# A change to a kernel

A Trainium2 kernel in raw Bass. Each change is traced through the code before it is run; then its result is given, and at the end why.

## The reference

~~~python
import numpy as np
import jax
import jax.numpy as jnp
def _softmax(x, axis=-1):
    return jax.nn.softmax(x, axis=axis)
def _gelu(x):
    return jax.nn.gelu(x, approximate=True)
def _silu(x):
    return jax.nn.silu(x)
def _sigmoid(x):
    return jax.nn.sigmoid(x)
def _layernorm(x, axis=-1, eps=1e-05):
    m = jnp.mean(x, axis=axis, keepdims=True)
    v = jnp.var(x, axis=axis, keepdims=True)
    return (x - m) / jnp.sqrt(v + eps)
def _scatter_add(tgt, idx, src, axis=0):
    return tgt.at[idx].add(src)
def _segment_sum(src, seg, n):
    return jax.ops.segment_sum(src, seg, n)
kernel_name = 'mk_adj_preln_d1_adj_r2_e39c36'
def setup_inputs(seed: int=0):
    np.random.seed(seed)
    _w = jnp.asarray
    def _rec_inputs():
        import jax
        import jax.numpy as jnp
        _gk = jax.random.key(seed)
        x = -0.0005207 + 1.001 * jax.random.normal(jax.random.fold_in(_gk, 1), (4096, 128), jnp.float32)
        _w = (1.0 + jnp.arange(4096, dtype=jnp.float32)) ** (-0.5)
        _w = _w / _w.mean()
        _pij = jnp.clip(0.00390625 * _w[:, None] * _w[None, :], 0.0, 1.0)
        _a = jax.random.uniform(jax.random.fold_in(_gk, 2), (4096, 4096)) < _pij
        adj = _a.astype(jnp.int32)
        return (x, adj)
    x, adj = _rec_inputs()
    def _L0_gnn_setup():
        import jax, jax.numpy as jnp
        import numpy as np
        ALPHA = 0.2
        NEG_INF = -9000000000000000.0
        key = jax.random.key(seed)
        k1, k2, k3, k4 = jax.random.split(key, 4)
        N, F_in, F_out = (4096, 128, 128)
        x = jax.random.normal(k1, (N, F_in), dtype=jnp.float32)
        adj = jax.random.randint(k2, (N, N), 0, 2, dtype=jnp.int32)
        W = jax.random.normal(k3, (F_in, F_out), dtype=jnp.float32) * (1.0 / np.sqrt(F_in))
        a = jax.random.normal(k4, (2 * F_out, 1), dtype=jnp.float32) * 0.05
        return {'x': x, 'adj': adj, 'W': W, 'a': a}
    _L0_gnn_all = _L0_gnn_setup()
    _L0_gnn_in = {k: v for k, v in _L0_gnn_all.items() if k in ('W', 'a')}
    del _L0_gnn_all
    return {'x': x, 'adj': adj, 'L0_gnn_W': _L0_gnn_in['W'], 'L0_gnn_a': _L0_gnn_in['a']}
def reference(x, adj, L0_gnn_W, L0_gnn_a):
    import jax
    import jax.numpy as jnp
    def _L0_gnn_ref(x, adj, W, a):
        import jax, jax.numpy as jnp
        import numpy as np
        ALPHA = 0.2
        NEG_INF = -9000000000000000.0
        h = x @ W
        F_out = h.shape[1]
        a1 = a[:F_out, 0]
        a2 = a[F_out:, 0]
        s1 = h @ a1
        s2 = h @ a2
        e = jax.nn.leaky_relu(s1[:, None] + s2[None, :], negative_slope=ALPHA)
        scores = jnp.where(adj > 0, e, NEG_INF)
        attention = jax.nn.softmax(scores, axis=1)
        h_prime = attention @ h
        return jax.nn.elu(h_prime)
    h = jnp.maximum(_layernorm(x, axis=-1), 0.0)
    x = x + _L0_gnn_ref(h, adj, L0_gnn_W, L0_gnn_a)
    return x
_drawn_inputs = setup_inputs
def setup_inputs(seed=0):
    import zlib
    import numpy as np
    out = dict(_drawn_inputs(seed))
    spreads = {}
    factors = {}
    for name, (base, spread) in spreads.items():
        noise = np.random.default_rng([zlib.crc32(name.encode()), seed]).standard_normal(out[name].shape)
        drawn = base * np.exp(spread * noise) if base else spread * noise
        out[name] = jnp.asarray(drawn.astype(out[name].dtype))
    for name, factor in factors.items():
        out[name] = (out[name] * factor).astype(out[name].dtype)
    return out
~~~

## The kernel

This version passes the check below.

~~~python
import concourse.bass as bass
from concourse import mybir
from contextlib import ExitStack
def gat_kernel(nc: bass.Bass, x: bass.AP, adj: bass.AP, adjT: bass.AP, W: bass.AP, wT: bass.AP, a: bass.AP,
               out: bass.AP):
    import math
    fp32 = mybir.dt.float32
    fp16 = mybir.dt.float16
    bf16 = mybir.dt.bfloat16
    i32 = mybir.dt.int32
    ALU = mybir.AluOpType
    ACT = mybir.ActivationFunctionType
    AX = mybir.AxisListType
    P = 128
    N, F = x.shape
    T = N // P
    GT = 4
    G = T // GT
    CHUNK = (1, 1, 2, 2, 2)
    C = len(CHUNK)
    UNITS = ((0, 1), (1, 2), (2, 4), (4, 6), (6, 7), (7, 8))
    ST = 8
    S = T // ST
    SC = ST * P
    SH = SC // 2
    HB = ST // 2
    QB = ST // 4
    R = 16
    MR = 8
    WR = 8
    XN = 4
    D = F + 1
    S1, NS2, H0, H1 = 0, 1, 2, F + 2
    HC = F + 2
    HW = F + 3
    EPS = 1e-5
    SLOPE = 0.2
    NEG = -9000000000000000.0
    LIFT = 2.0 ** 96
    LOGTOP = 11 * math.log(2.0)
    LOGSCALE = 10 * math.log(2.0)
    TRUNC = 1.0 - 2.0 ** -11
    FP16_TOP = 65000.0
    GB = 2
    GB0 = 4
    LAST = 4
    WARM = 24
    EARLY = 4
    COPY_AT, ELU_AT, ADD_AT, OUT_AT = 5, (9, 11, 13, 15), 2, 20
    TINY = 2.0 ** -76
    MEAN = 2.0 ** -4
    TINY_BLOCK = T - LAST - 1
    SMAX = 3.75
    RUNNING = math.log(2.0)
    NORM2_MAX, NORM2_MIN = 7.5, 2.0 ** -8
    x_v = x.rearrange("(p t) f -> p t f", p=P)
    out_v = out.rearrange("(p t) f -> p t f", p=P)
    adj_v = adj.rearrange("(p t) n -> t p n", p=P)
    ctx = ExitStack()
    with ctx:
        def sb(name, shape, dt=fp32):
            return ctx.enter_context(nc.sbuf_tensor(name, shape, dt))
        def sem(name):
            return ctx.enter_context(nc.semaphore(name))
        xs = sb("xs", [P, T, F])
        xm = sb("xm", [P, ST, F])
        ww = sb("ww", [P, HC])
        wT_sb = sb("wT_sb", [P, F])
        a_sb = sb("a_sb", [P, 2])
        ident = sb("ident", [P, P])
        bst = sb("bst", [P, T, 6])
        mv = sb("mv", [P, T, 2])
        logv = sb("logv", [P, T])
        rstd = sb("rstd", [P, T])
        shift = sb("shift", [P, T])
        ysum = sb("ysum", [P, G + 1])
        square = sb("square", [P, P])
        mean_rows = sb("mean_rows", [64, D], fp16)
        tiny = sb("tiny", [64, P], bf16)
        hs = sb("hs", [P, T, HW])
        norm2 = sb("norm2", [P, 1])
        low = sb("low", [P, 1])
        runmin = sb("runmin", [P, 1])
        bias_v = sb("bias_v", [P, 1])
        ext = sb("ext", [P, 3])
        viol = sb("viol", [P, 6])
        flag = sb("flag", [P, 1], i32)
        cqf = sb("cqf", [P, T, 2])
        cqp = sb("cqp", [P, T, 2])
        vf = sb("vf", [P, T])
        cp = sb("cp", [P, N])
        gs = sb("gs", [P, T, 2 * D], fp16)
        ring = sb("ring", [P, R, SC], i32)
        mask = sb("mask", [P, MR, SC], bf16)
        w = sb("w", [P, WR, SC])
        xn = w[:, WR - 3:WR - 1, :].rearrange("p b (g k f) -> p (b g) k f", g=2, k=GT)
        yT = w[:, WR - 1, :].rearrange("p (g n) -> p g n", g=2)
        acc = sb("acc", [P, ST, D])
        rt = sb("rt", [P, ST])
        res = sb("res", [P, ST, F])
        en = sb("en", [P, ST, F])
        c_rows = en[0:T - ST, 0, :]
        scratch = nc.dram_tensor("c_scratch", [T - ST, P], fp32)
        row_adj = ring[:, 0:4, :].rearrange("p k n -> p (k n)")
        scores = w[:, 0:4, :].rearrange("p b n -> p (b n)")
        penalty = ring[:, 4:8, :].rearrange("p k n -> p (k n)").bitcast(fp32)
        scores_t = scores.rearrange("p (q t) -> p t q", t=T)
        s2_bc = cp[:, :]
        s2_bc_t = cp[:, :].rearrange("p (q t) -> p t q", t=T)
        late = w[:, WR - 1, :]
        probs_T = late[:, 0:GT * P]
        g_hp = late[:, 512:512 + F]
        g_en = late[:, 512 + F:512 + 2 * F]
        g_res = late[:, 512 + 2 * F:512 + 3 * F]
        g_cols = late[:, 512 + 3 * F:512 + 3 * F + 4]
        neg_max, den = g_cols[:, 0:1], g_cols[:, 1:2]
        ps = ctx.enter_context(nc.psum_tensor("ps", [P, 8, 512], fp32))
        cqp16 = cqp[:, :, :].bitcast(fp16).rearrange("p t (c h) -> p t c h", h=2)
        w16 = [w[:, k, :].bitcast(fp16).rearrange("p (n h) -> p n h", h=2) for k in range(WR)]
        x_in = [sem(f"x_in{c}") for c in range(C)]
        a_in = sem("a_in")
        w_in = sem("w_in")
        adj_in = [sem(f"adj_in{k}") for k in range(R)]
        out_done = sem("out_done")
        last_out = sem("last_out")
        ident_zero = sem("ident_zero")
        ident_ready = sem("ident_ready")
        consts_ready = sem("consts_ready")
        wa_mm = sem("wa_mm")
        ww_ready = sem("ww_ready")
        norm_ready = sem("norm_ready")
        stats_step = sem("stats_step")
        var_ready = sem("var_ready")
        log_ready = sem("log_ready")
        rstd_ready = sem("rstd_ready")
        shift_ready = sem("shift_ready")
        xn_pool = sem("xn_pool")
        xn_dve = sem("xn_dve")
        xT_ready = sem("xT_ready")
        yT_ready = sem("yT_ready")
        h_mm = sem("h_mm")
        h_act = sem("h_act")
        h_dve = sem("h_dve")
        ysum_ready = sem("ysum_ready")
        mean_mm = sem("mean_mm")
        mean_hi = sem("mean_hi")
        mean_ready = sem("mean_ready")
        low_ready = sem("low_ready")
        low_turned = sem("low_turned")
        bias_ready = sem("bias_ready")
        dve_step = sem("dve_step")
        viol_ready = sem("viol_ready")
        viol_turned = sem("viol_turned")
        flag_ready = sem("flag_ready")
        cq_exp = sem("cq_exp")
        cq_hi = sem("cq_hi")
        cq_ready = sem("cq_ready")
        v_ready = sem("v_ready")
        c_turned = sem("c_turned")
        c_copied = sem("c_copied")
        rows_turned = sem("rows_turned")
        rows_ready = sem("rows_ready")
        rows_out = sem("rows_out")
        c_in = sem("c_in")
        g_hi = sem("g_hi")
        g_lo = sem("g_lo")
        mask_ready = sem("mask_ready")
        w_ready = sem("w_ready")
        mask_half = sem("mask_half")
        w_half = sem("w_half")
        w_used = sem("w_used")
        acc_done = sem("acc_done")
        hi_copied = sem("hi_copied")
        acc_ready = sem("acc_ready")
        rt_ready = sem("rt_ready")
        exp_ready = sem("exp_ready")
        relu_ready = sem("relu_ready")
        elu_ready = sem("elu_ready")
        en_free = sem("en_free")
        acc_free = sem("acc_free")
        xm_ready = sem("xm_ready")
        last_relu = sem("last_relu")
        relu_x = sem("relu_x")
        last_res = sem("last_res")
        gen_col = sem("gen_col")
        gen_row = sem("gen_row")
        gen_s2 = sem("gen_s2")
        gen_adj = sem("gen_adj")
        gen_step = sem("gen_step")
        gen_scores = sem("gen_scores")
        gen_probs = sem("gen_probs")
        gen_turned = sem("gen_turned")
        gen_copied = sem("gen_copied")
        gen_num = sem("gen_num")
        gen_min = sem("gen_min")
        gen_exp = sem("gen_exp")
        gen_res = sem("gen_res")
        gen_out = sem("gen_out")
        DVE_TILES = [1, 1, 1, 1, 1, 1, 1, 3]
        H_DVE = (6,)
        H_ACT = tuple(g for g in range(G) if g not in H_DVE)
        RUN_GROUPS = G // 2
        block = ctx.enter_context(nc.Block())
        def unit_of(g):
            return [a <= g < b for a, b in UNITS].index(True)
        def h_tiles(g):
            v = ps[:, 2 + 2 * (g % 2):4 + 2 * (g % 2), :].rearrange("p b (k c) -> p (b k) c", k=2)
            return hs[:, g * GT:(g + 1) * GT, 0:HC], v[:, :, 0:HC]
        def wait_h(eng, n):
            if any(g < n for g in H_ACT):
                eng.wait_ge(h_act, len([g for g in H_ACT if g < n]))
            if any(g < n for g in H_DVE):
                eng.wait_ge(h_dve, len([g for g in H_DVE if g < n]))
        def chosen(eng):
            eng.wait_ge(flag_ready, 1)
            return eng.value_load(flag[0:1, 0:1], min_val=0, max_val=1)
        @block.sync
        def _(sp):
            at = 0
            for c in range(C):
                b = slice(at * GT, (at + CHUNK[c]) * GT)
                sp.dma_start(xs[:, b, :], x_v[:, b, :]).then_inc(x_in[c], 16)
                at += CHUNK[c]
            for k in range(R):
                sp.dma_start(ring[:, k, :], adjT[k]).then_inc(adj_in[k], 16)
            with sp.Fori(1, S * T // R) as r:
                for k in range(R):
                    sp.wait_ge(mask_ready, r * R + (k - R + 1))
                    sp.dma_start(ring[:, k, :], adjT[r * R + k]).then_inc(adj_in[k], 16)
            for half in range(2):
                sp.wait_ge(last_res, 2 * half + 2)
                t = (S - 1) * ST + half * HB
                sp.dma_start(out_v[:, t:t + HB, :], res[:, half * HB:(half + 1) * HB, :]).then_inc(last_out, 16)
            general = chosen(sp)
            sp.wait_ge(last_out, 32)
            with sp.If(general == 1):
                sp.wait_ge(mask_ready, S * T)
                sp.dma_start(row_adj, adj_v[0]).then_inc(gen_adj, 16)
                with sp.Fori(1, T) as t:
                    sp.wait_ge(gen_scores, t)
                    sp.dma_start(row_adj, adj_v[t]).then_inc(gen_adj, 16)
        @block.gpsimd
        def _(pool):
            nc.gpsimd.memset(ident[:, :], 0.0).then_inc(ident_zero, 1)
            pool.wait_ge(ident_zero, 1)
            nc.gpsimd.affine_select(out=ident[:, :], in_=ident[:, :], compare_op=ALU.not_equal, fill=1.0,
                                    base=0, pattern=[[-1, P]], channel_multiplier=1).then_inc(ident_ready, 1)
            nc.gpsimd.memset(mean_rows[:, F:D], N * MEAN / 2)
            nc.gpsimd.memset(tiny[:, :], TINY / 32)
            nc.gpsimd.memset(hs[:, :, H1:HW], 1.0).then_inc(consts_ready, 1)
            nc.gpsimd.memset(acc[:, :, F], 1.0).then_inc(acc_free, 1)
            for g in range(G):
                pool.wait_ge(shift_ready, unit_of(g) + 1)
                if g >= XN:
                    pool.wait_ge(xT_ready, g - XN + 1)
                for k in range(GT - DVE_TILES[g]):
                    t = g * GT + k
                    last = nc.gpsimd.tensor_scalar(xn[:, g % XN, k, :], xs[:, t, :], rstd[:, t:t + 1],
                                                   shift[:, t:t + 1], ALU.mult, ALU.add)
                last.then_inc(xn_pool, 1)
            pool.wait_ge(rows_ready, 1)
            pool.dma_start(scratch[:, :], c_rows).then_inc(rows_out, 16)
            pool.wait_ge(rows_out, 16)
            pool.dma_start(cp[:, SC:N], scratch[:, :].rearrange("t q -> (t q)").partition_broadcast(P)).then_inc(c_in, 16)
            with pool.Fori(0, S - 1) as s:
                pool.wait_ge(elu_ready, s + 1)
                nc.gpsimd.tensor_tensor(res[:, :, :], en[:, :, :], xs[:, bass.ds(s * ST, ST), :],
                                        ALU.add).then_inc(en_free, 1)
                pool.wait_ge(en_free, s + 1)
                pool.dma_start(out_v[:, bass.ds((s + 1) * ST - ST, ST), :], res[:, :, :]).then_inc(out_done, 16)
                pool.wait_ge(out_done, s * 16 + 16)
            pool.wait_ge(xm_ready, 1)
            for k in range(4):
                b = slice(k * QB, (k + 1) * QB)
                pool.wait_ge(last_relu, k + 1)
                nc.gpsimd.tensor_tensor(res[:, b, :], res[:, b, :], xm[:, b, :], ALU.add).then_inc(relu_x, 1)
            general = chosen(pool)
            with pool.If(general == 1):
                pool.wait_ge(last_out, 32)
                with pool.Fori(0, T) as t:
                    pool.wait_ge(gen_res, t + 1)
                    pool.dma_start(out_v[:, bass.ds(t, 1), :], g_res.unsqueeze(1)).then_inc(gen_out, 16)
                pool.wait_ge(gen_out, 16 * T)
        @block.tensor
        def _(pe):
            def turn(g):
                pe.wait_ge(xn_pool, g + 1)
                pe.wait_ge(xn_dve, g + 1)
                if g >= 2:
                    pe.wait_ge(yT_ready, g - 1)
                for k in range(GT):
                    last = nc.tensor.transpose(ps[:, g % 2, k * P:(k + 1) * P], xn[:, g % XN, k, :], ident[:, :])
                last.then_inc(xT_ready, 1)
            def c_wide(n):
                for k in range(GT):
                    last = nc.tensor.transpose(ps[:, 6 + n, k * P:(k + 1) * P],
                                               cqp[:, n * GT + k, 0:1].to_broadcast([P, P]), ident[:, :])
                last.then_inc(c_turned, 1)
            pe.wait_ge(ident_ready, 1)
            for k in range(WARM):
                nc.tensor.transpose(ps[:, 7, 0:P], ident[:, :], ident[:, :])
            pe.wait_ge(w_in, 32)
            pe.wait_ge(a_in, 16)
            nc.tensor.matmul(ps[:, 7, 0:2], wT_sb[:, :], a_sb[:, :], start=True, stop=True).then_inc(wa_mm, 1)
            turn(0)
            pe.wait_ge(ww_ready, 1)
            for g in range(G):
                if g + 1 < G:
                    turn(g + 1)
                pe.wait_ge(yT_ready, g + 1)
                if g >= 2:
                    wait_h(pe, g - 1)
                for k in range(GT):
                    last = nc.tensor.matmul(ps[:, 2 + 2 * (g % 2) + k // 2, (k % 2) * 256:(k % 2) * 256 + HC],
                                            yT[:, g % 2, k * P:(k + 1) * P], ww[:, :], start=True, stop=True)
                last.then_inc(h_mm, 1)
                if g == 2:
                    pe.wait_ge(cq_ready, 1)
                    c_wide(0)
                    c_wide(1)
                if g == 5:
                    pe.wait_ge(low_ready, 1)
                    pe.wait_ge(c_copied, 1)
                    nc.tensor.transpose(ps[:, 6, 0:P], low[:, :].to_broadcast([P, P]), ident[:, :]).then_inc(low_turned, 1)
            def products(s, first, jb, banks):
                if banks[0] == 0:
                    if first:
                        pe.wait_ge(g_lo, jb + 1)
                    if first and jb == TINY_BLOCK:
                        pe.wait_ge(mean_ready, 1)
                    if jb == T - 1:
                        pe.wait_ge(w_half, s + 1)
                    else:
                        pe.wait_ge(w_ready, s * T + (jb + 1))
                if banks[0] == HB and jb == T - 1:
                    pe.wait_ge(w_ready, s * T + T)
                for i in banks:
                    hi = w16[jb % WR][:, i * P:(i + 1) * P, 1]
                    lo = w16[jb % WR][:, i * P:(i + 1) * P, 0]
                    nc.tensor.matmul(ps[:, i, 0:2 * D], hi, gs[:, jb, :], start=(jb == 0), stop=False)
                    if jb == TINY_BLOCK:
                        nc.tensor.matmul(ps[:, i, 0:D], tiny[:, :], mean_rows[:, :], start=False, stop=False)
                    last = nc.tensor.matmul(ps[:, i, 0:D], lo, gs[:, jb, 0:D], start=False, stop=(jb == T - 1))
                if jb == T - 1:
                    last.then_inc(acc_done, 1)
                elif banks[-1] == ST - 1:
                    last.then_inc(w_used, 1)
            def quarters(s, first):
                for quarter in range(4):
                    for jb in range(T - LAST, T):
                        products(s, first, jb, range(quarter * QB, (quarter + 1) * QB))
            pe.wait_ge(c_copied, 2)
            pe.wait_ge(consts_ready, 1)
            wait_h(pe, G - 1)
            for jb in range(GB):
                products(0, True, jb, range(0, HB))
            pe.wait_ge(ysum_ready, 1)
            pe.wait_ge(bias_ready, 1)
            nc.tensor.matmul(ps[:, 6, 0:F], square[:, :], ww[:, H0:H1], start=True, stop=True).then_inc(mean_mm, 1)
            pe.wait_ge(cq_ready, 2)
            nc.tensor.transpose(ps[0:T - ST, 7, 0:P], cqp[:, ST:T, 0], ident[:, :]).then_inc(rows_turned, 1)
            for jb in range(GB, GB0):
                products(0, True, jb, range(0, HB))
            wait_h(pe, G)
            for jb in range(GB0):
                products(0, True, jb, range(HB, HB + 2))
            pe.wait_ge(mean_ready, 1)
            pe.wait_ge(rows_ready, 1)
            for jb in range(GB0):
                products(0, True, jb, range(HB + 2, ST))
            for jb in range(GB0, T - LAST, GB):
                for half in range(2):
                    for k in range(GB):
                        products(0, True, jb + k, range(half * HB, (half + 1) * HB))
            quarters(0, True)
            with pe.Fori(1, S) as s:
                for jb in range(0, T - LAST, GB):
                    for half in range(2):
                        if jb == 0:
                            pe.wait_ge(acc_ready, (s - 1) * 2 + (half + 1))
                        for k in range(GB):
                            products(s, False, jb + k, range(half * HB, (half + 1) * HB))
                quarters(s, False)
            pe.wait_ge(viol_ready, 1)
            pe.wait_ge(acc_ready, (S - 1) * 2 + 1)
            nc.tensor.transpose(ps[0:1, 0, 0:P], viol[:, 0:1], ident[:, :]).then_inc(viol_turned, 1)
            general = chosen(pe)
            with pe.If(general == 1):
                pe.wait_ge(acc_ready, (S - 1) * 2 + 4)
                pe.wait_ge(exp_ready, S - 1 + 4)
                with pe.Fori(0, T) as t:
                    pe.wait_ge(gen_col, t + 1)
                    nc.tensor.matmul(ps[:, 0, 0:P], square[:, :], ident[:, :], start=True, stop=True).then_inc(gen_row, 1)
                with pe.Fori(0, T) as t:
                    pe.wait_ge(gen_probs, t + 1)
                    for g in range(G):
                        for k in range(GT):
                            last = nc.tensor.transpose(ps[:, 0, k * P:(k + 1) * P], scores_t[:, g * GT + k, :],
                                                       ident[:, :])
                        last.then_inc(gen_turned, 1)
                        pe.wait_ge(gen_copied, t * G + (g + 1))
                        for k in range(GT):
                            j = g * GT + k
                            last = nc.tensor.matmul(ps[:, 1, 0:F], probs_T[:, k * P:(k + 1) * P], hs[:, j, H0:H1],
                                                    start=(j == 0), stop=(j == T - 1))
                    last.then_inc(gen_num, 1)
        @block.scalar
        def _(act):
            nc.scalar.preload_act_table_set("natural_log_exp_and_others")
            act.dma_start(a_sb[:, :], a).then_inc(a_in, 16)
            act.dma_start(wT_sb[:, :], wT).then_inc(w_in, 16)
            act.dma_start(ww[:, H0:H1], W).then_inc(w_in, 16)
            def deviations(u):
                act.wait_ge(var_ready, u + 1)
                b = slice(UNITS[u][0] * GT, UNITS[u][1] * GT)
                nc.scalar.activation(logv[:, b], mv[:, b, 1], ACT.Ln, bias=EPS).then_inc(log_ready, 1)
                act.wait_ge(log_ready, u + 1)
                nc.scalar.activation(rstd[:, b], logv[:, b], ACT.Exp, scale=-0.5).then_inc(rstd_ready, 1)
            def rectify(g):
                act.wait_ge(xT_ready, g + 1)
                if g >= 2:
                    act.wait_ge(h_mm, g - 1)
                nc.scalar.activation(yT[:, g % 2, :], ps[:, g % 2, :], ACT.Relu,
                                     accum_out=ysum[:, g:g + 1]).then_inc(yT_ready, 1)
            def read_h(g):
                act.wait_ge(h_mm, g + 1)
                to, of = h_tiles(g)
                nc.scalar.copy(to, of).then_inc(h_act, 1)
            def factors(b):
                nc.scalar.activation(cqf[:, b, :], hs[:, b, S1:NS2 + 1], ACT.Exp, bias=LOGTOP,
                                     scale=1.0 - SLOPE).then_inc(cq_exp, 1)
            def g_high(t):
                act.wait_ge(v_ready, 1 if t < RUN_GROUPS * GT else 2)
                nc.scalar.activation(gs[:, t, 0:D], hs[:, t, H0:HW], ACT.Copy, scale=vf[:, t:t + 1]).then_inc(g_hi, 1)
            def sanitise(s, jb, first):
                act.wait_ge(adj_in[jb % R], 16 * (s * (T // R) + (jb // R + 1)))
                if not (first and jb < MR):
                    act.wait_ge(w_ready, s * T + (jb - MR + 1))
                if jb == T - 1:
                    nc.scalar.activation(mask[:, jb % MR, 0:SH], ring[:, jb % R, 0:SH], ACT.Relu,
                                         scale=LIFT).then_inc(mask_half, 1)
                    nc.scalar.activation(mask[:, jb % MR, SH:SC], ring[:, jb % R, SH:SC], ACT.Relu,
                                         scale=LIFT).then_inc(mask_ready, 1)
                else:
                    nc.scalar.activation(mask[:, jb % MR, :], ring[:, jb % R, :], ACT.Relu,
                                         scale=LIFT).then_inc(mask_ready, 1)
            deviations(0)
            act.wait_ge(w_in, 32)
            nc.scalar.activation(square[:, :], wT_sb[:, :], ACT.Square, accum_out=norm2[:, :]).then_inc(norm_ready, 1)
            deviations(1)
            rectify(0)
            deviations(2)
            rectify(1)
            read_h(0)
            read_h(1)
            act.wait_ge(h_act, 2)
            factors(slice(0, ST))
            rectify(2)
            deviations(3)
            rectify(3)
            read_h(2)
            deviations(4)
            sanitise(0, 0, True)
            rectify(4)
            deviations(5)
            read_h(3)
            rectify(5)
            sanitise(0, 1, True)
            read_h(4)
            rectify(6)
            read_h(5)
            act.wait_ge(bias_ready, 1)
            nc.scalar.activation(vf[:, 0:RUN_GROUPS * GT], hs[:, 0:RUN_GROUPS * GT, NS2], ACT.Exp, bias=bias_v[:, :],
                                 scale=-1.0).then_inc(v_ready, 1)
            rectify(7)
            act.wait_ge(consts_ready, 1)
            g_high(0)
            g_high(1)
            sanitise(0, 2, True)
            read_h(7)
            act.wait_ge(h_act, len(H_ACT))
            act.wait_ge(h_dve, len(H_DVE))
            factors(slice(ST, T))
            nc.scalar.activation(vf[:, RUN_GROUPS * GT:T], hs[:, RUN_GROUPS * GT:T, NS2], ACT.Exp, bias=bias_v[:, :],
                                 scale=-1.0).then_inc(v_ready, 1)
            g_high(2)
            g_high(3)
            sanitise(0, 3, True)
            g_high(4)
            act.wait_ge(mean_mm, 1)
            nc.scalar.mul(mean_rows[:, 0:F], ps[0:64, 6, 0:F], MEAN).then_inc(mean_hi, 1)
            act.wait_ge(rows_turned, 1)
            nc.scalar.copy(c_rows, ps[0:T - ST, 7, 0:P]).then_inc(rows_ready, 1)
            def copy_high(s):
                act.wait_ge(acc_free, s + 1)
                for half in range(2):
                    act.wait_ge(acc_done, s * 4 + (2 * half + 2))
                    b = half * HB
                    nc.scalar.copy(acc[:, b:b + HB, :], ps[:, b:b + HB, 0:D]).then_inc(hi_copied, 1)
            def elu_part(s, part):
                if part == 0:
                    act.wait_ge(rt_ready, s + 1)
                    act.wait_ge(en_free, s)
                if part == 2:
                    act.wait_ge(exp_ready, s + 1)
                for b in range((part % 2) * HB, (part % 2 + 1) * HB):
                    if part < 2:
                        last = nc.scalar.activation(en[:, b, :], acc[:, b, 0:F], ACT.Exp, scale=rt[:, b:b + 1])
                    else:
                        last = nc.scalar.activation(acc[:, b, 0:F], acc[:, b, 0:F], ACT.Relu, scale=rt[:, b:b + 1])
                if part == 1:
                    last.then_inc(exp_ready, 1)
                if part == 3:
                    last.then_inc(relu_ready, 1)
            def masks(s, first):
                for jb in range(T):
                    if not first or jb >= EARLY:
                        sanitise(s, jb, first)
                    if first and EARLY <= jb < T - 1:
                        g_high(jb + 1)
                    if jb == COPY_AT and not first:
                        copy_high(s - 1)
                    if not first and jb in ELU_AT:
                        elu_part(s - 1, ELU_AT.index(jb))
            masks(0, True)
            with act.Fori(1, S) as s:
                masks(s, False)
            nc.scalar.activation(xm[:, :, :], xs[:, (S - 1) * ST:T, :], ACT.Identity, bias=-1.0).then_inc(xm_ready, 1)
            act.wait_ge(acc_free, S)
            act.wait_ge(en_free, S - 1)
            for k in range(4 + 1):
                if k < 4:
                    b = slice(k * QB, (k + 1) * QB)
                    act.wait_ge(acc_done, (S - 1) * 4 + k + 1)
                    nc.scalar.copy(acc[:, b, :], ps[:, b, 0:D]).then_inc(hi_copied, 1)
                if k >= 1:
                    act.wait_ge(rt_ready, (S - 1) + k)
                    for b in range((k - 1) * QB, k * QB):
                        last = nc.scalar.activation(en[:, b, :], acc[:, b, 0:F], ACT.Exp, scale=rt[:, b:b + 1])
                    last.then_inc(exp_ready, 1)
            general = chosen(act)
            with act.If(general == 1):
                with act.Fori(0, T) as t:
                    act.wait_ge(gen_scores, t + 1)
                    nc.scalar.activation(scores, scores, ACT.Exp, bias=neg_max, accum_out=den).then_inc(gen_probs, 1)
                    for g in range(G):
                        act.wait_ge(gen_turned, t * G + (g + 1))
                        nc.scalar.copy(probs_T, ps[:, 0, :]).then_inc(gen_copied, 1)
                    act.wait_ge(gen_min, t + 1)
                    nc.scalar.activation(g_en, g_en, ACT.Exp).then_inc(gen_exp, 1)
        @block.vector
        def _(dve):
            steps = [0]
            def step(ins):
                steps[0] += 1
                ins.then_inc(dve_step, 1)
                dve.wait_ge(dve_step, steps[0])
            first_of = [sum(CHUNK[:c]) for c in range(C)]
            def moments(g):
                if g in first_of:
                    dve.wait_ge(x_in[first_of.index(g)], 16)
                for t in range(g * GT, (g + 1) * GT):
                    nc.vector.bn_stats(bst[:, t, :], xs[:, t, :]).then_inc(stats_step, 1)
            def aggregate(u):
                dve.wait_ge(stats_step, UNITS[u][1] * GT)
                for t in range(UNITS[u][0] * GT, UNITS[u][1] * GT):
                    last = nc.vector.bn_aggr(mv[:, t, :], bst[:, t, :])
                last.then_inc(var_ready, 1)
            def shifts(u):
                b = slice(UNITS[u][0] * GT, UNITS[u][1] * GT)
                dve.wait_ge(rstd_ready, u + 1)
                nc.vector.scalar_tensor_tensor(shift[:, b], mv[:, b, 0], -1.0, rstd[:, b], ALU.mult,
                                               ALU.mult).then_inc(shift_ready, 1)
            def normalise(g):
                dve.wait_ge(rstd_ready, unit_of(g) + 1)
                if g >= XN:
                    dve.wait_ge(xT_ready, g - XN + 1)
                for k in range(GT - DVE_TILES[g], GT):
                    t = g * GT + k
                    last = nc.vector.tensor_scalar(xn[:, g % XN, k, :], xs[:, t, :], mv[:, t, 0:1],
                                                   rstd[:, t:t + 1], ALU.subtract, ALU.mult)
                last.then_inc(xn_dve, 1)
            def c_copy(n):
                dve.wait_ge(c_turned, n + 1)
                nc.vector.tensor_copy(cp[:, n * SH:(n + 1) * SH], ps[:, 6 + n, :]).then_inc(c_copied, 1)
            def split(n, b):
                dve.wait_ge(cq_exp, n)
                nc.vector.tensor_scalar(cqp16[:, b, :, 1], cqf[:, b, :], FP16_TOP, TRUNC, ALU.min,
                                        ALU.mult).then_inc(cq_hi, 1)
                dve.wait_ge(cq_hi, n)
                nc.vector.scalar_tensor_tensor(cqp16[:, b, :, 0], cqf[:, b, :], FP16_TOP, cqp16[:, b, :, 1], ALU.min,
                                               ALU.subtract).then_inc(cq_ready, 1)
            moments(0)
            aggregate(0)
            moments(1)
            shifts(0)
            normalise(0)
            aggregate(1)
            moments(2)
            dve.wait_ge(wa_mm, 1)
            nc.vector.tensor_copy(ww[:, S1:S1 + 1], ps[:, 7, 0:1])
            nc.vector.tensor_scalar(ww[:, NS2:NS2 + 1], ps[:, 7, 1:2], -1.0, None, ALU.mult).then_inc(ww_ready, 1)
            shifts(1)
            normalise(1)
            moments(3)
            aggregate(2)
            moments(4)
            shifts(2)
            normalise(2)
            moments(5)
            normalise(3)
            aggregate(3)
            split(1, slice(0, ST))
            moments(6)
            shifts(3)
            normalise(4)
            aggregate(4)
            moments(7)
            shifts(4)
            normalise(5)
            aggregate(5)
            normalise(6)
            c_copy(0)
            shifts(5)
            normalise(G - 1)
            wait_h(dve, RUN_GROUPS)
            nc.vector.tensor_reduce(low[:, :], hs[:, 0:RUN_GROUPS * GT, NS2], AX.X, ALU.min).then_inc(low_ready, 1)
            c_copy(1)
            dve.wait_ge(low_turned, 1)
            step(nc.vector.tensor_reduce(runmin[:, :], ps[:, 6, 0:P], AX.X, ALU.min))
            nc.vector.tensor_scalar(bias_v[:, :], runmin[:, :], LOGSCALE, None, ALU.add).then_inc(bias_ready, 1)
            def weights(s, jb, first):
                if first and jb == 0:
                    dve.wait_ge(c_copied, 2)
                if first and jb == WR - 3:
                    dve.wait_ge(xT_ready, G)
                if first and jb == WR - 1:
                    dve.wait_ge(h_mm, G)
                if not first and jb == 0:
                    dve.wait_ge(c_in, 16)
                if jb < T - 1:
                    dve.wait_ge(mask_ready, s * T + (jb + 1))
                if jb >= WR:
                    dve.wait_ge(w_used, s * (T - 1) + (jb - WR + 1))
                elif not first and jb < WR - 1:
                    dve.wait_ge(w_used, (s - 1) * (T - 1) + (T - WR + jb + 1))
                elif not first:
                    dve.wait_ge(acc_done, s * 4)
                if jb == T - 1:
                    dve.wait_ge(mask_half, s + 1)
                    nc.vector.scalar_tensor_tensor(
                        w[:, jb % WR, 0:SH], cp[:, bass.ds(s * SC, SH)], cqp[:, jb, 1:2],
                        mask[:, jb % MR, 0:SH], ALU.max, ALU.min).then_inc(w_half, 1)
                    dve.wait_ge(mask_ready, s * T + T)
                    nc.vector.scalar_tensor_tensor(
                        w[:, jb % WR, SH:SC], cp[:, bass.ds(s * SC + SH, SH)], cqp[:, jb, 1:2],
                        mask[:, jb % MR, SH:SC], ALU.max, ALU.min).then_inc(w_ready, 1)
                else:
                    nc.vector.scalar_tensor_tensor(
                        w[:, jb % WR, :], cp[:, bass.ds(s * SC, SC)], cqp[:, jb, 1:2],
                        mask[:, jb % MR, :], ALU.max, ALU.min).then_inc(w_ready, 1)
            def g_low(t):
                dve.wait_ge(g_hi, t + 1)
                nc.vector.scalar_tensor_tensor(gs[:, t, D:2 * D], hs[:, t, H0:HW], vf[:, t:t + 1], gs[:, t, 0:D],
                                               ALU.mult, ALU.subtract).then_inc(g_lo, 1)
            def read_h(g):
                dve.wait_ge(h_mm, g + 1)
                to, of = h_tiles(g)
                nc.vector.tensor_copy(to, of).then_inc(h_dve, 1)
            weights(0, 0, True)
            read_h(6)
            g_low(0)
            weights(0, 1, True)
            g_low(1)
            dve.wait_ge(yT_ready, G)
            step(nc.vector.reduce_sum(ysum[:, G:G + 1], ysum[:, 0:G], AX.X))
            nc.vector.tensor_copy(square[:, :], ysum[:, G:G + 1].to_broadcast([P, P])).then_inc(ysum_ready, 1)
            split(2, slice(ST, T))
            for jb in range(2, GB0):
                weights(0, jb, True)
                g_low(jb)
            dve.wait_ge(mean_hi, 1)
            nc.vector.scalar_tensor_tensor(mean_rows[32:64, 0:F], ps[32:64, 6, 0:F], MEAN, mean_rows[32:64, 0:F],
                                           ALU.mult, ALU.subtract).then_inc(mean_ready, 1)
            for jb in range(GB0, T):
                weights(0, jb, True)
                g_low(jb)
            def add_low(s):
                for half in range(2):
                    dve.wait_ge(hi_copied, s * 2 + (half + 1))
                    b = slice(half * HB, (half + 1) * HB)
                    nc.vector.tensor_tensor(acc[:, b, :], acc[:, b, :], ps[:, b, D:2 * D], ALU.add).then_inc(acc_ready, 1)
            with dve.Fori(1, S) as s:
                for jb in range(T):
                    weights(s, jb, False)
                    if jb == ADD_AT:
                        add_low(s - 1)
                    if jb == ADD_AT + 1:
                        dve.wait_ge(acc_ready, s * 2)
                        nc.vector.reciprocal(rt[:, :], acc[:, :, F]).then_inc(rt_ready, 1)
                    if jb == OUT_AT:
                        dve.wait_ge(relu_ready, s)
                        nc.vector.scalar_tensor_tensor(en[:, :, :], en[:, :, :], -1.0, acc[:, :, 0:F], ALU.add,
                                                       ALU.min).then_inc(acc_free, 1)
                        dve.wait_ge(acc_free, s + 1)
                        dve.sem_inc(elu_ready, 1)
            dve.wait_ge(norm_ready, 1)
            nc.vector.tensor_reduce(ext[:, 0:1], hs[:, :, S1:NS2 + 1], AX.XY, ALU.max)
            nc.vector.tensor_reduce(ext[:, 1:2], hs[:, :, NS2], AX.X, ALU.min)
            nc.vector.tensor_scalar(viol[:, 3:4], norm2[:, :], -NORM2_MAX, None, ALU.add)
            step(nc.vector.tensor_scalar(viol[:, 4:5], norm2[:, :], -1.0, NORM2_MIN, ALU.mult, ALU.add))
            nc.vector.tensor_scalar(viol[:, 1:2], ext[:, 0:1], -SMAX, None, ALU.add)
            nc.vector.tensor_scalar(viol[:, 2:3], ext[:, 1:2], -1.0, -SMAX, ALU.mult, ALU.add)
            step(nc.vector.scalar_tensor_tensor(viol[:, 5:6], runmin[:, :], -RUNNING, ext[:, 1:2], ALU.add, ALU.subtract))
            nc.vector.reduce_max(viol[:, 0:1], viol[:, 1:6], AX.X).then_inc(viol_ready, 1)
            for k in range(4 + 1):
                if k < 4:
                    b = slice(k * QB, (k + 1) * QB)
                    dve.wait_ge(hi_copied, (S - 1) * 2 + k + 1)
                    nc.vector.tensor_tensor(acc[:, b, :], acc[:, b, :], ps[:, b, D:2 * D],
                                            ALU.add).then_inc(acc_ready, 1)
                    dve.wait_ge(acc_ready, (S - 1) * 2 + k + 1)
                    nc.vector.reciprocal(rt[:, b], acc[:, b, F]).then_inc(rt_ready, 1)
                    dve.wait_ge(rt_ready, (S - 1) + k + 1)
                    if k == 0:
                        dve.wait_ge(out_done, 16 * (S - 1))
                    for i in range(k * QB, (k + 1) * QB):
                        last = nc.vector.tensor_scalar(res[:, i, :], acc[:, i, 0:F], rt[:, i:i + 1], 0.0,
                                                       ALU.mult, ALU.max)
                    last.then_inc(last_relu, 1)
                if k >= 1:
                    b = slice((k - 1) * QB, k * QB)
                    dve.wait_ge(exp_ready, S - 1 + k)
                    dve.wait_ge(relu_x, k)
                    nc.vector.scalar_tensor_tensor(res[:, b, :], en[:, b, :], 1.0, res[:, b, :], ALU.min,
                                                   ALU.add).then_inc(last_res, 1)
            dve.wait_ge(viol_turned, 1)
            step(nc.vector.reduce_max(viol[0:1, 0:1], ps[0:1, 0, 0:P], AX.X))
            nc.vector.tensor_scalar(flag[0:1, :], viol[0:1, 0:1], 0.0, None, ALU.is_gt).then_inc(flag_ready, 1)
            general = chosen(dve)
            with dve.If(general == 1):
                dve.wait_ge(acc_done, S * 4)
                dve.wait_ge(last_out, 32)
                dve.wait_ge(mean_mm, 1)
                with dve.Fori(0, T) as t:
                    nc.vector.tensor_scalar(square[:, :], hs[:, bass.ds(t, 1), NS2].to_broadcast([P, P]), -1.0, None,
                                            ALU.mult).then_inc(gen_col, 1)
                    dve.wait_ge(gen_row, t + 1)
                    nc.vector.tensor_copy(s2_bc_t[:, bass.ds(t, 1), :],
                                          ps[:, 0, 0:P].unsqueeze(1)).then_inc(gen_s2, 1)
                    dve.wait_ge(gen_s2, t + 1)
                STEPS = 8
                def row_tile(t, first):
                    done = [0]
                    def gstep(ins):
                        done[0] += 1
                        ins.then_inc(gen_step, 1)
                        dve.wait_ge(gen_step, t * STEPS + done[0])
                    dve.wait_ge(gen_adj, 16 * (t + 1))
                    nc.vector.tensor_scalar(penalty, row_adj, 0.0, NEG, ALU.is_le, ALU.mult)
                    gstep(nc.vector.tensor_scalar(scores, s2_bc, hs[:, bass.ds(t, 1), S1], None, ALU.add))
                    gstep(nc.vector.scalar_tensor_tensor(scores, scores, SLOPE, scores, ALU.mult, ALU.max))
                    gstep(nc.vector.tensor_tensor(scores, scores, penalty, ALU.add))
                    gstep(nc.vector.reduce_max(g_cols[:, 2:3], scores, AX.X))
                    nc.vector.tensor_scalar(neg_max, g_cols[:, 2:3], -1.0, None, ALU.mult).then_inc(gen_scores, 1)
                    dve.wait_ge(gen_probs, t + 1)
                    gstep(nc.vector.reciprocal(g_cols[:, 3:4], den))
                    dve.wait_ge(gen_num, t + 1)
                    if not first:
                        dve.wait_ge(gen_out, 16 * t)
                    gstep(nc.vector.tensor_scalar(g_hp, ps[:, 1, 0:F], g_cols[:, 3:4], None, ALU.mult))
                    nc.vector.tensor_scalar(g_en, g_hp, 0.0, None, ALU.min).then_inc(gen_min, 1)
                    dve.wait_ge(gen_exp, t + 1)
                    gstep(nc.vector.tensor_scalar(g_hp, g_hp, 0.0, -1.0, ALU.max, ALU.add))
                    gstep(nc.vector.tensor_tensor(g_hp, g_hp, g_en, ALU.add))
                    nc.vector.tensor_tensor(g_res.unsqueeze(1), g_hp.unsqueeze(1), xs[:, bass.ds(t, 1), :],
                                            ALU.add).then_inc(gen_res, 1)
                row_tile(0, True)
                with dve.Fori(1, T) as t:
                    row_tile(t, False)
    return nc
def kernel(x, adj, L0_gnn_W, L0_gnn_a):
    import numpy as _np
    import concourse.bacc as _bacc
    from concourse import mybir as _mybir
    from concourse.bass_utils import run_bass_kernel_spmd as _run
    nc = _bacc.Bacc("TRN2", target_bir_lowering=False, num_devices=1)
    x, adj, W, a = (_np.asarray(v) for v in (x, adj, L0_gnn_W, L0_gnn_a))
    blocks = adj.reshape(128, 4, 8, 128, 32).transpose(1, 4, 3, 2, 0).reshape(128, 128, 1024)
    arrays = {
        "x": _np.ascontiguousarray(x),
        "adj": _np.ascontiguousarray(adj),
        "adjT": _np.ascontiguousarray(blocks),
        "W": _np.ascontiguousarray(W),
        "wT": _np.ascontiguousarray(W.T),
        "a": _np.ascontiguousarray(a.reshape(2, 128).T),
    }
    args = [nc.dram_tensor(f"in_{n}", v.shape, _mybir.dt.from_np(v.dtype), kind="ExternalInput").ap()
            for n, v in arrays.items()]
    args.append(nc.dram_tensor("out", x.shape, _mybir.dt.float32, kind="ExternalOutput").ap())
    gat_kernel(nc, *args)
    r = _run(nc, [{f"in_{n}": v for n, v in arrays.items()}], core_ids=[0])
    return r.results[0]["out"]
~~~

## The check

Each version is built for the chip and then run in the instruction-level simulator with its race detector on. The run must end, and the outputs must be finite and agree with the reference within bounds. A version can fail by a data race, a semaphore race, a deadlock, NaN or inf, wrong values, a read of memory that it has not written, or a refusal by the build. The simulator fills memory that was never written with NaN and refuses most reads of bytes that still belong to an earlier tile.

## Change 1, to the kernel above

~~~diff
--- before.py
+++ after.py
@@ -46,7 +46,7 @@
     LAST = 4
     WARM = 24
     EARLY = 4
-    COPY_AT, ELU_AT, ADD_AT, OUT_AT = 5, (9, 11, 13, 15), 2, 20
+    COPY_AT, ELU_AT, RECIP_AT, OUT_AT = 5, (9, 11, 13, 15), 3, 20
     TINY = 2.0 ** -76
     MEAN = 2.0 ** -4
     TINY_BLOCK = T - LAST - 1
@@ -170,7 +170,6 @@
         w_half = sem("w_half")
         w_used = sem("w_used")
         acc_done = sem("acc_done")
-        hi_copied = sem("hi_copied")
         acc_ready = sem("acc_ready")
         rt_ready = sem("rt_ready")
         exp_ready = sem("exp_ready")
@@ -337,7 +336,8 @@
                 for i in banks:
                     hi = w16[jb % WR][:, i * P:(i + 1) * P, 1]
                     lo = w16[jb % WR][:, i * P:(i + 1) * P, 0]
-                    nc.tensor.matmul(ps[:, i, 0:2 * D], hi, gs[:, jb, :], start=(jb == 0), stop=False)
+                    nc.tensor.matmul(ps[:, i, 0:D], hi, gs[:, jb, 0:D], start=(jb == 0), stop=False)
+                    nc.tensor.matmul(ps[:, i, 0:D], hi, gs[:, jb, D:2 * D], start=False, stop=False)
                     if jb == TINY_BLOCK:
                         nc.tensor.matmul(ps[:, i, 0:D], tiny[:, :], mean_rows[:, :], start=False, stop=False)
                     last = nc.tensor.matmul(ps[:, i, 0:D], lo, gs[:, jb, 0:D], start=False, stop=(jb == T - 1))
@@ -382,11 +382,12 @@
                             products(s, False, jb + k, range(half * HB, (half + 1) * HB))
                 quarters(s, False)
             pe.wait_ge(viol_ready, 1)
-            pe.wait_ge(acc_ready, (S - 1) * 2 + 1)
+            pe.wait_ge(last_relu, 1)
+            pe.wait_ge(exp_ready, S - 1 + 1)
             nc.tensor.transpose(ps[0:1, 0, 0:P], viol[:, 0:1], ident[:, :]).then_inc(viol_turned, 1)
             general = chosen(pe)
             with pe.If(general == 1):
-                pe.wait_ge(acc_ready, (S - 1) * 2 + 4)
+                pe.wait_ge(last_relu, 4)
                 pe.wait_ge(exp_ready, S - 1 + 4)
                 with pe.Fori(0, T) as t:
                     pe.wait_ge(gen_col, t + 1)
@@ -496,7 +497,7 @@
                 for half in range(2):
                     act.wait_ge(acc_done, s * 4 + (2 * half + 2))
                     b = half * HB
-                    nc.scalar.copy(acc[:, b:b + HB, :], ps[:, b:b + HB, 0:D]).then_inc(hi_copied, 1)
+                    nc.scalar.copy(acc[:, b:b + HB, :], ps[:, b:b + HB, 0:D]).then_inc(acc_ready, 1)
             def elu_part(s, part):
                 if part == 0:
                     act.wait_ge(rt_ready, s + 1)
@@ -528,16 +529,11 @@
             nc.scalar.activation(xm[:, :, :], xs[:, (S - 1) * ST:T, :], ACT.Identity, bias=-1.0).then_inc(xm_ready, 1)
             act.wait_ge(acc_free, S)
             act.wait_ge(en_free, S - 1)
-            for k in range(4 + 1):
-                if k < 4:
-                    b = slice(k * QB, (k + 1) * QB)
-                    act.wait_ge(acc_done, (S - 1) * 4 + k + 1)
-                    nc.scalar.copy(acc[:, b, :], ps[:, b, 0:D]).then_inc(hi_copied, 1)
-                if k >= 1:
-                    act.wait_ge(rt_ready, (S - 1) + k)
-                    for b in range((k - 1) * QB, k * QB):
-                        last = nc.scalar.activation(en[:, b, :], acc[:, b, 0:F], ACT.Exp, scale=rt[:, b:b + 1])
-                    last.then_inc(exp_ready, 1)
+            for k in range(4):
+                act.wait_ge(rt_ready, (S - 1) + k + 1)
+                for b in range(k * QB, (k + 1) * QB):
+                    last = nc.scalar.activation(en[:, b, :], ps[:, b, 0:F], ACT.Exp, scale=rt[:, b:b + 1])
+                last.then_inc(exp_ready, 1)
             general = chosen(act)
             with act.If(general == 1):
                 with act.Fori(0, T) as t:
@@ -685,17 +681,10 @@
             for jb in range(GB0, T):
                 weights(0, jb, True)
                 g_low(jb)
-            def add_low(s):
-                for half in range(2):
-                    dve.wait_ge(hi_copied, s * 2 + (half + 1))
-                    b = slice(half * HB, (half + 1) * HB)
-                    nc.vector.tensor_tensor(acc[:, b, :], acc[:, b, :], ps[:, b, D:2 * D], ALU.add).then_inc(acc_ready, 1)
             with dve.Fori(1, S) as s:
                 for jb in range(T):
                     weights(s, jb, False)
-                    if jb == ADD_AT:
-                        add_low(s - 1)
-                    if jb == ADD_AT + 1:
+                    if jb == RECIP_AT:
                         dve.wait_ge(acc_ready, s * 2)
                         nc.vector.reciprocal(rt[:, :], acc[:, :, F]).then_inc(rt_ready, 1)
                     if jb == OUT_AT:
@@ -716,16 +705,13 @@
             for k in range(4 + 1):
                 if k < 4:
                     b = slice(k * QB, (k + 1) * QB)
-                    dve.wait_ge(hi_copied, (S - 1) * 2 + k + 1)
-                    nc.vector.tensor_tensor(acc[:, b, :], acc[:, b, :], ps[:, b, D:2 * D],
-                                            ALU.add).then_inc(acc_ready, 1)
-                    dve.wait_ge(acc_ready, (S - 1) * 2 + k + 1)
-                    nc.vector.reciprocal(rt[:, b], acc[:, b, F]).then_inc(rt_ready, 1)
+                    dve.wait_ge(acc_done, (S - 1) * 4 + k + 1)
+                    nc.vector.reciprocal(rt[:, b], ps[:, b, F]).then_inc(rt_ready, 1)
                     dve.wait_ge(rt_ready, (S - 1) + k + 1)
                     if k == 0:
                         dve.wait_ge(out_done, 16 * (S - 1))
                     for i in range(k * QB, (k + 1) * QB):
-                        last = nc.vector.tensor_scalar(res[:, i, :], acc[:, i, 0:F], rt[:, i:i + 1], 0.0,
+                        last = nc.vector.tensor_scalar(res[:, i, :], ps[:, i, 0:F], rt[:, i:i + 1], 0.0,
                                                        ALU.mult, ALU.max)
                     last.then_inc(last_relu, 1)
                 if k >= 1:
~~~

### Trace

1. The diff, hunk by hunk.
 - Constants: `ADD_AT` = 2 becomes `RECIP_AT` = 3.
 - Semaphore `hi_copied` is removed.
 - `products`: the 2D-wide matmul into `ps[:, i, 0:2 * D]` becomes two matmuls, both into `ps[:, i, 0:D]`.
 - PE tail: the `viol` transpose and the general branch wait on `last_relu` and `exp_ready` instead of `acc_ready`.
 - `copy_high`: the scalar copy now increments `acc_ready`.
 - Scalar tail: the quarter copies go, and Exp reads `ps[:, b, 0:F]`.
 - Vector loop: `add_low` goes, and the reciprocal moves to jb 3.
 - Vector tail: reciprocal and relu read `ps` after `acc_done`.

2. Constants. N=4096, F=128, T=32, S=4, D=129, QB=2, HB=4. Every printed use of `ADD_AT` and `hi_copied` is removed or replaced: `copy_high`, `add_low`, both tails and the jb tests. No undefined name remains.

3. Accumulation. Does the second matmul erase or double anything? At jb=0, `start=True` clears bank i's bits and writes hi·g_hi into columns 0..128. The next matmul has `start=False` over the same columns, whose bits are set, so it adds hi·g_lo. Then lo·g_hi adds. At jb=27 the tiny matmul adds `mean_rows`. Later blocks add again, and the last lo matmul at jb=31 carries stop. The old kernel summed the two column ranges afterwards, so the value is the same up to fp32 rounding. Both operands are fp16 and the output is 129 fp32 columns, within a bank. `pe.wait_ge(g_lo, jb + 1)` still covers both halves of `gs`. This closes.

4. `acc_ready` counts in the loop. For s=1, `copy_high(0)` gives 1 and 2. PE waits `(s - 1) * 2 + (half + 1)` = 1 before banks 0-3 and 2 before banks 4-7. The copy of each half is now the only reader of those banks, so its completion frees them. For s=2 the values are 3 and 4, and for s=3 they are 5 and 6. No other increment of `acc_ready` remains, and no wait asks for more than 6. The copies have one producing queue, so the counts are unambiguous.

5. Can the vector wait at jb=3 deadlock? For s=1, `weights(1, 3)` waits `w_used` = 32-8+3+1 = 28, which is blocks 0 to 27, all before the quarters. DVE then waits `acc_ready` 2. ACT reaches `copy_high(0)` after `sanitise(1, 5)`, which needs `w_ready` 32+5-8+1 = 30, already given. The copy waits `acc_free` 1 from Pool and `acc_done` 2 then 4. PE reaches 4 using only s=0 weights. Then DVE goes on, and ACT's `elu_part` at jb=9 waits `rt_ready` 1. `sanitise(1, 9)` needs `w_ready` 34, already given. For s=2 and s=3, `acc_free` 2 and 3 come from the preceding OUT_AT. No cycle.

6. SBUF hazards of `acc` and `rt`. DVE reads `acc[:, :, F]` after both copies. ACT's Exp waits `rt_ready`, which follows `acc_ready`, so its own copies have completed. ACT Relu overwrites columns 0:F after `exp_ready`; DVE reads it after `relu_ready`; the next copy waits `acc_free`. The next reciprocal follows `relu_ready`, so no reader of `rt` is live. Closed.

7. PE tail. `viol` transposes into bank 0. It waits `last_relu` 1, so DVE's reads of banks 0 and 1 are done, and `exp_ready` 4: three from the loop plus the first tail group. DVE reaches its first relu without `viol_turned`, which it awaits only after the k loop. ACT's first Exp group needs `rt_ready` 4, and before it `acc_free` 4 and `en_free` 3, none of which needs `viol_turned`. So there is no deadlock, and both readers of bank 0 are finished.

8. Vector tail, k=0. `dve.wait_ge(acc_done, 13)` orders banks 0 and 1 behind the PE. The reciprocal reads `ps[:, 0:2, F]`, one PSUM tensor input, writing SBUF: legal. It increments `rt_ready` to 4. DVE then waits `rt_ready` 4 and `out_done` 48, and runs `tensor_scalar` from `ps[:, 0, 0:F]` and `ps[:, 1, 0:F]`. In the final group, `acc_done` 16 and `rt_ready` 7 match their producers.

9. Scalar tail, k=0. `act.wait_ge(rt_ready, 4)` is met by that same reciprocal, which itself followed `acc_done`, so PE data is complete. ACT then reads `ps[:, 0, 0:F]` and `ps[:, 1, 0:F]`. Is this ordered against DVE's `tensor_scalar` on those banks? ACT waits for no `last_relu`, and DVE waits `exp_ready` for group k-1 only in the second half of trip k, after the relu of group k. For k=1, both engines are released by `rt_ready` 5 and both read banks 2 and 3; k=2 gives banks 4 and 5, k=3 gives 6 and 7. All four quadrants are involved. Nothing orders the pair.

10. Does a pair of reads matter? As a plain data hazard it would not, since no byte changes. But the Trainium skill's PSUM page states that any two different engines on one bank and quadrant at once raise `PSUM_COLLISION`, ScalarE read with VectorE read included, and that colliding readers mostly get wrong data. The chip does not arbitrate. The old tail kept them apart: DVE's add on quarter k ran after ACT's copy of that quarter, while ACT's next copy used other banks, and the relu and Exp both read SBUF.

11. The other cross-engine bank uses touched here. In the loop only ACT reads the result banks, with PE held by `acc_ready`. In the tail, PE has written quarter k before `acc_done`, and its next writes go to different banks. The general branch waits `last_relu` 4 and `exp_ready` 7. These are clean.

12. Remaining values. `en` in the tail is written after `en_free` 3 and `acc_free` 4. `res` is written after `out_done` 48. The formula min(exp,1)+relu+(x-1) is unchanged, and the denominator column F of `ps` now carries all three terms. Neither NaN nor an uninitialised read appears.

13. Weighing. Counts, arithmetic and waits hold everywhere. The one fault is step 9: ACT's Exp and DVE's relu released together on the same two banks with no order. It is a bank conflict by the hardware rule, and likely to overlap in time for k=1 to 3. Whether the race check treats read against read as a conflict is the only doubt; if it does not, the version passes. The forecast is a PSUM bank conflict in the tail, held with moderate confidence.

Verdict before the run: it fails with a data race (chance of passing: 45 in 100).

### Result

The version failed with a data race.

~~~text
PsumBankConflict: PSUM bank conflict (core 0): DVE READ(ps) and the earlier Activation READ(ps) both use PSUM bank 0, partitions 0-31, and nothing orders them: the earlier instruction is Activation instruction #257 and engine DVE is only synchronized with Activation instructions through #255.
Prior Instruction I-2863 : ACT Activation wait:S[rt_ready]>=4 out=[dt.float32@en_set:[[1024, 128], [1, 128]]] in=[dt.float32@ps_set:[[4096, 128], [1, 128]], 0, dt.float32@rt_set:[[8, 128], [1, 1]], 0] func=ActivationFunctionType.Exp 
Current Instruction I-3510 : DVE TensorScalarPtr wait:S[out_done]>=48 out=[dt.float32@res_set:[[1024, 128], [1, 128]]] in=[dt.float32@ps_set:[[4096, 128], [1, 128]], dt.float32@rt_set:[[8, 128], [1, 1]], 0] op0=AluOpType.mult reverse0=False op1=AluOpType.max reverse1=False apply_transpose=False is_tensor_scalar_addr=False is_scalar_tensor_tensor=False is_tensor_tensor_scan=False negate_second_output=False 
~~~

## Trying a fix

Step 9 found it. The message's Activation read is group 0's Exp, released by `rt_ready` 4; its DVE read is the relu, waiting `out_done` 48, on bank 0. A repair that keeps both direct reads must order each pair; all four groups share one loop, so one wait on `last_relu` suffices.

~~~diff
--- before.py
+++ after.py
@@ -532,4 +532,5 @@
             for k in range(4):
                 act.wait_ge(rt_ready, (S - 1) + k + 1)
+                act.wait_ge(last_relu, k + 1)
                 for b in range(k * QB, (k + 1) * QB):
                     last = nc.scalar.activation(en[:, b, :], ps[:, b, 0:F], ACT.Exp, scale=rt[:, b:b + 1])
~~~

Each Exp group now follows both DVE reads of its two banks, while DVE's next group reads other banks. DVE waits for `exp_ready` of group k-1 only after relu k, and that Exp needs `last_relu` k, already given, so no cycle arises. `last_relu` has one producing queue and reaches 4. The remaining risk is another fault hidden behind the first, perhaps in the PE tail or the general branch, but those waits cover both readers. Chance of passing: 90 in 100.

The patched version passed the check.

The pass confirms the cause and closes all four groups (not run on a chip). The patch cures the fault: each Exp in the tail follows the relu of its own group, so the two engines read those banks in turn. It keeps the direct reads from `ps` and gives up the freedom of Exp and relu of one group to run together. The older wait on `rt_ready` stays, now implied by `last_relu`.

## Why change 1 failed

The deciding rule is in the Trainium skill's PSUM page: two engines may not use one bank and quadrant at once, reads against reads included. Before the change, Activation's copy was the first reader of each quarter, DVE's add waited for it through `hi_copied`, and relu and Exp read `acc` in SBUF.

A chip would be exposed too: the page measured ScalarE-read with VectorE-read raising `PSUM_COLLISION`, and found that colliding readers mostly get wrong data. Whether these reads overlap in time was not measured.

The trace in hindsight. The forecast was right. Step 9 decided it, and step 10 supplied the rule that read against read counts.

Step 1 is false in "the reciprocal moves to jb 3": `ADD_AT + 1` was already 2 + 1 = 3, so it stays at jb 3.

Step 13 left open whether the check treats two reads as a conflict; the message settles that it does. Step 13 expected overlap for k=1 to 3, while the reported pair is k=0, because the check asks for order and not for measured overlap. The patched version supports steps 3 to 5, since it keeps the split matmuls and the loop, and step 7, since the PE tail is untouched.

To carry over. When a change makes two engines use PSUM directly, as here by dropping an SBUF copy, check that waits order every pair of accesses by different engines to one bank and quadrant, reads against reads included. A shared release such as `rt_ready` starts both readers and orders neither after the other.
